# A change to a kernel

A Trainium2 kernel in raw Bass. Each change is traced through the code before it is run; then its result is given, and at the end why.

## The inputs

The reference program's inputs, by name, type and shape:

~~~text
x: float32 [6250, 128]
src: int32 [100000]
dst: int32 [100000]
edge_attr_16: float32 [100000, 16]
edge_attr_64: float32 [100000, 64]
edge_type_16: int32 [100000]
edge_weight: float32 [100000]
node_vec: float32 [6250]
L0_gnn_W_rel: float32 [3, 16, 128, 128]
L0_gnn_b_rel: float32 [3, 128]
L0_gnn_W_loop: float32 [3, 128, 128]
L0_gnn_W_gat: float32 [3, 128, 128]
L0_gnn_attn_l: float32 [3, 4, 32]
L0_gnn_attn_r: float32 [3, 4, 32]
L0_gnn_b_gat: float32 [3, 128]
L0_gnn_W_fuse: float32 [256, 128]
L0_gnn_b_fuse: float32 [128]
L0_gnn_W_gate: float32 [129, 128]
L0_gnn_b_gate: float32 [128]
L1_gnn_W1: float32 [128, 128]
L1_gnn_b1: float32 [128]
L1_gnn_g1: float32 [128]
L1_gnn_bt1: float32 [128]
L1_gnn_We1: float32 [256, 128]
L1_gnn_be1: float32 [128]
L1_gnn_We2: float32 [128, 1]
L1_gnn_be2: float32 [1]
L1_gnn_Wn1: float32 [128, 128]
L1_gnn_bn1: float32 [128]
L1_gnn_Wn2: float32 [128, 1]
L1_gnn_bn2: float32 [1]
L1_gnn_Wg: float32 [256, 128]
L1_gnn_bg: float32 [128]
L1_gnn_g2: float32 [128]
L1_gnn_bt2: float32 [128]
L2_gnn_W_lin: float32 [128, 128]
L2_gnn_W_edge: float32 [128, 16]
L2_gnn_att_src: float32 [1, 4, 32]
L2_gnn_att_dst: float32 [1, 4, 32]
L2_gnn_att_edge: float32 [1, 4, 32]
L2_gnn_bias: float32 [128]
L2_gnn_ln_gamma: float32 [128]
L2_gnn_ln_beta: float32 [128]
L3_gnn_Wt: float32 [1, 64]
L3_gnn_bt: float32 [64]
L3_gnn_Wq1: float32 [128, 128]
L3_gnn_bq1: float32 [128]
L3_gnn_Wk1: float32 [128, 128]
L3_gnn_bk1: float32 [128]
L3_gnn_Wv1: float32 [128, 128]
L3_gnn_bv1: float32 [128]
L3_gnn_We1: float32 [128, 128]
L3_gnn_Wskip1: float32 [128, 128]
L3_gnn_bskip1: float32 [128]
L3_gnn_Wq2: float32 [128, 128]
L3_gnn_bq2: float32 [128]
L3_gnn_Wk2: float32 [128, 128]
L3_gnn_bk2: float32 [128]
L3_gnn_Wv2: float32 [128, 128]
L3_gnn_bv2: float32 [128]
L3_gnn_We2: float32 [128, 128]
L3_gnn_Wskip2: float32 [128, 128]
L3_gnn_bskip2: float32 [128]
~~~

## The kernel

This version passes the check below. Parts that the changes do not touch are left out, as marked.

~~~python
from contextlib import ExitStack
import concourse.bass as bass
from concourse import mybir
F32 = mybir.dt.float32
BF16 = mybir.dt.bfloat16
I32 = mybir.dt.int32
U32 = mybir.dt.uint32
ALU = mybir.AluOpType
ACT = mybir.ActivationFunctionType
AX = mybir.AxisListType.X
P = 128
NODES, EDGES, D = 6250, 100000, 128
# ... lines 13 to 23 left out
GPS = 4
ST = GPS * GT
NGROUPS = (EDGES + NBINS * (GE - 1)) // GE
NSUPER = -(-NGROUPS // GPS)
# ... lines 28 to 34 left out
RING = 4
# ... lines 36 to 43 left out
class Chain:
    def __init__(self, engine, sem, start=0):
        self.engine, self.sem, self.start, self.n = engine, sem, start, 0
    def link(self, ins):
        ins.then_inc(self.sem, 1)
        self.n += 1
        self.engine.wait_ge(self.sem, self.start + self.n)
    def later(self, ins):
        ins.then_inc(self.sem, 1)
        self.n += 1
    def mark(self, ins):
        ins.then_inc(self.sem, 1)
        self.n += 1
        return self.n
    def until(self, mark):
        self.engine.wait_ge(self.sem, self.start + mark)
    def catch_up(self):
        if self.n:
            self.engine.wait_ge(self.sem, self.start + self.n)
    def end(self, per):
        assert self.n == per, self.n
def hold(engine, sem, value):
    if not isinstance(value, int) or value > 0:
        engine.wait_ge(sem, value)
def park(engine):
    engine.nop(nofuse=True)
# ... lines 70 to 98 left out
    def buffer(self, name, shape=(P, NB, D), dt=F32):
        return self.stack.enter_context(self.g.nc.sbuf_tensor(f"{self.name}_{name}", list(shape), dt))
    def gathers_before(self, slots=RING):
        before = list(self.g.seen)
# ... lines 103 to 105 left out
    def semaphore(self, name):
        self.used.append(self.stack.enter_context(self.g.nc.semaphore(f"{self.name}_{name}")))
        return self.used[-1]
# ... lines 109 to 111 left out
        ins = pe.transpose(g.bank[0][:, j * D:(j + 1) * D], src[:, j, :], g.ident[:, :])
# ... lines 113 to 158 left out
    rel = layer is not None
# ... lines 160 to 171 left out
        loaded, wflip, wkept = p.semaphore("weights_in"), p.semaphore("weight_flipped"), p.semaphore("weight_kept")
        tile_ready, flipped, kept = p.semaphore("tile_ready"), p.semaphore("flipped"), p.semaphore("kept")
        z_made, z_kept, rows_ready = p.semaphore("z_made"), p.semaphore("z_kept"), p.semaphore("rows_ready")
        dst_kept, rows_out, chain = p.semaphore("dst_kept"), p.semaphore("rows_out"), p.semaphore("chain")
        loop_made, loop_kept, score_in = p.semaphore("loop_made"), p.semaphore("loop_kept"), p.semaphore("score_in")
        rel_made, even_kept, odd_kept = p.semaphore("rel_made"), p.semaphore("even_kept"), p.semaphore("odd_kept")
# ... lines 178 to 323 left out
        rel, gat, hc = p.buffer("rel"), p.buffer("gat"), p.buffer("hc")
        relT, gatT, denom = p.buffer("relT"), p.buffer("gatT"), p.buffer("denom", (P, NB, HEADS))
        stat, square = p.buffer("stat", (P, 4, NB)), p.buffer("square")
        loaded, tile_ready, flipped, kept = (p.semaphore("weights_in"), p.semaphore("tile_ready"), p.semaphore("flipped"),
                                             p.semaphore("kept"))
        made, gate_in, gate_made, chain = (p.semaphore("product_made"), p.semaphore("gate_in"), p.semaphore("gate_made"),
                                           p.semaphore("chain"))
# ... lines 331 to 370 left out
                def step(t):
                    hold(act, made, M * t)
                    keep_flipped(act, g, relT, flipped, F * t + 1, kept)
                    keep_flipped(act, g, gatT, flipped, F * t + 2, kept)
                    if gated:
                        act.wait_ge(made, M * t + 1)
                        keep_flipped(act, g, relT, flipped, F * t + 3, kept)
                        act.wait_ge(gate_in, t + 1)
                        act.activation(flat(gat), flat(rel), ACT.Sigmoid).then_inc(gate_made, 1)
                    if last:
                        deviation(act, stat, variance_ready, t + 1, deviation_ready)
# ... lines 382 to 424 left out
        loaded, nv_zero, tile_ready, flipped, kept = (p.semaphore("weights_in"), p.semaphore("node_vec_cleared"),
                                                      p.semaphore("tile_ready"), p.semaphore("flipped"), p.semaphore("kept"))
        made, bank_read, rows_ready, rows_out, chain = (p.semaphore("product_made"), p.semaphore("product_read"),
                                                        p.semaphore("rows_ready"), p.semaphore("rows_out"),
                                                        p.semaphore("chain"))
# ... lines 430 to 445 left out
                def step(t):
                    sp.wait_ge(rows_ready, t + 1)
                    park(sp)
                    sp.wait_ge(a_kept, t + 1)
                    park(sp)
                    sp.dma_start(tab[:, bins_of(t), :], row[:, :, :]).then_inc(rows_out, 16)
# ... lines 452 to 456 left out
                def step(t):
                    hold(pe, kept, 2 * t)
                    flip(pe, g, cur, tile_ready, t + 1, flipped)
                    pe.wait_ge(kept, 2 * t + 1)
                    hold(pe, bank_read, 2 * t)
                    product(pe, g, 1, [(curT, w1[:, :])], made)
                    flip(pe, g, hc, h_ready, t + 1, flipped)
                    pe.wait_ge(kept, 2 * t + 2)
                    hold(pe, a_kept, t)
                    product(pe, g, 2, [(curT, we1[:, 0, :])], made)
                    product(pe, g, 3, [(curT, we1[:, 1, :])], made)
# ... lines 468 to 470 left out
                def step(t):
                    hold(act, made, 3 * t)
                    keep_flipped(act, g, curT, flipped, 2 * t + 1, kept)
                    deviation(act, stat, variance_ready, t + 1, deviation_ready)
                    act.wait_ge(made, 3 * t + 1)
                    keep_flipped(act, g, curT, flipped, 2 * t + 2, kept)
                    act.wait_ge(made, 3 * t + 2)
                    hold(act, rows_out, 16 * t)
                    act.activation(row[:, :, D:2 * D], bank_tiles(g, 2), ACT.Copy).then_inc(a_kept, 1)
# ... lines 480 to 517 left out
        gin, gate, square, stat = p.buffer("gin"), p.buffer("gate"), p.buffer("square"), p.buffer("stat", (P, 4, NB))
        loaded, tile_ready, flipped, kept = (p.semaphore("weights_in"), p.semaphore("tile_ready"), p.semaphore("flipped"),
                                             p.semaphore("kept"))
        made, gate_in, gate_made, chain = (p.semaphore("product_made"), p.semaphore("gate_in"), p.semaphore("gate_made"),
                                           p.semaphore("chain"))
# ... lines 523 to 533 left out
                def step(t):
                    hold(pe, kept, 2 * t)
                    flip(pe, g, hc, tile_ready, 2 * t + 1, flipped)
                    pe.wait_ge(kept, 2 * t + 1)
                    flip(pe, g, ag, tile_ready, 2 * t + 2, flipped)
                    pe.wait_ge(kept, 2 * t + 2)
                    hold(pe, gate_in, t)
                    product(pe, g, 1, [(hT, wg[:, 0, :]), (aT, wg[:, 1, :])], made)
# ... lines 542 to 544 left out
                def step(t):
                    hold(act, made, t)
                    keep_flipped(act, g, hT, flipped, 2 * t + 1, kept)
                    keep_flipped(act, g, aT, flipped, 2 * t + 2, kept)
                    act.wait_ge(gate_in, t + 1)
                    act.activation(flat(gate), flat(gin), ACT.Sigmoid).then_inc(gate_made, 1)
                    deviation(act, stat, variance_ready, 2 * t + 1, deviation_ready)
                    deviation(act, stat, variance_ready, 2 * t + 2, deviation_ready)
# ... lines 553 to 583 left out
        loaded, low_ready, low_made, chain = (p.semaphore("weights_in"), p.semaphore("low_ready"), p.semaphore("low_made"),
                                              p.semaphore("chain"))
# ... lines 586 to 594 left out
                def step(t):
                    deviation(act, stat, variance_ready, 2 * t + 1, deviation_ready)
                    act.wait_ge(low_ready, t + 1)
                    act.activation(flat(low), flat(low), ACT.Exp).then_inc(low_made, 1)
                    deviation(act, stat, variance_ready, 2 * t + 2, deviation_ready)
# ... lines 600 to 621 left out
def conv_sources(g, k, inp):
    a, nc = g.a, g.nc
    with Pass(g, f"source3{k}") as p:
# ... lines 625 to 628 left out
        loaded, tile_ready, flipped, kept = (p.semaphore("weights_in"), p.semaphore("tile_ready"), p.semaphore("flipped"),
                                             p.semaphore("kept"))
        made, taken, rows_ready, rows_out, chain = (p.semaphore("product_made"), p.semaphore("products_taken"),
                                                    p.semaphore("rows_ready"), p.semaphore("rows_out"), p.semaphore("chain"))
# ... lines 633 to 639 left out
                def step(t):
                    sp.wait_ge(rows_ready, t + 1)
                    park(sp)
                    sp.dma_start(tab[:, bins_of(t), :], row[:, :, :]).then_inc(rows_out, 16)
# ... lines 644 to 648 left out
                def step(t):
                    hold(pe, taken, t)
                    flip(pe, g, cur, tile_ready, t + 1, flipped)
                    pe.wait_ge(kept, t + 1)
                    for bank, n in ((1, "k"), (2, "v"), (3, "q"), (0, "skip")):
                        product(pe, g, bank, [(curT, w[n][:, :])], made)
# ... lines 655 to 657 left out
                def step(t):
                    hold(act, made, 4 * t)
                    keep_flipped(act, g, curT, flipped, t + 1, kept)
# ... lines 661 to 687 left out
def conv_close(g, last):
    nc = g.nc
    with Pass(g, f"close3{int(last)}") as p:
        y, square, stat = p.buffer("y"), p.buffer("square"), p.buffer("stat", (P, 4, NB))
        denom = p.buffer("denom", (P, NB, HEADS))
        chain, variance_ready, deviation_ready = (p.semaphore("chain"), p.semaphore("variance_ready"),
                                                  p.semaphore("deviation_ready"))
        written = p.semaphore("result_written")
        PER = ATTENDED_LINKS + (3 + NORM_LINKS if last else 1)
        with nc.Block() as block:
            if last:
# ... lines 699 to 702 left out
                def _(sp):
                    sp.wait_ge(chain, NSTEPS * PER)
                    full = (NBINS - 1) * P
                    sp.dma_start(g.out[0:full, :].rearrange("(b p) c -> p b c", p=P), g.x[:, 0:NBINS - 1, :]
                                 ).then_inc(written, 16)
                    sp.dma_start(g.out[full:NODES, :], g.x[0:LAST, NBINS - 1, :]).then_inc(written, 16)
                    sp.wait_ge(written, 32)
            @block.vector
            def _(v):
                def step(t):
                    d = Chain(v, chain, t * PER)
                    attended(v, d, g, t, y, denom)
                    skip = g.acc[:, bins_of(t), 0:D]
                    if last:
                        d.link(v.tensor_tensor(y[:, :, :], y[:, :, :], skip, ALU.add))
                        d.link(v.tensor_tensor(y[:, :, :], y[:, :, :], g.x[:, bins_of(t), :], ALU.add))
                        normalise(v, d, y, square, stat, variance_ready, deviation_ready, t + 1)
                        d.link(v.tensor_scalar(g.x[:, bins_of(t), :], y[:, :, :], 1.0, None, ALU.mult))
                    else:
                        d.link(v.tensor_tensor(g.h[:, bins_of(t), :], y[:, :, :], skip, ALU.add))
                    d.end(PER)
                steps(v, NSTEPS, step)
def superblocks(engine, step):
    def full(q, s):
        n, m = s + 2, s + 1
        step((q + n // RING, n % RING), (q + m // RING, m % RING), (q, s))
    step((0, 0), None, None)
    step((0, 1), (0, 0), None)
    for q in range((NSUPER - 2) // RING):
        for s in range(RING):
            full(q, s)
# ... lines 734 to 750 stand in the diff
    return (qs[0] + (qs[1] + 1) // RING, (qs[1] + 1) % RING)
def tiles_of(u):
    return bass.ds(u * ST, ST)
def load_bins(engine, g, u, first=0, count=GPS):
    at = g.bin_row[0:1, u * GPS + first:u * GPS + first + count]
    _, bins = g.nc.values_load_multi_w_load_instructions(
        at, engines=(engine.engine,), min_val=0, max_val=NBINS - 1,
        skip_runtime_bounds_check_because="the chip bounds every bin number by the last bin where it is made")
    return list(bins)
def make_onehot(v, g, u, onehot, onehot_made, place1=None):
    place1 = g.place1[:, :] if place1 is None else place1
    v.tensor_tensor(onehot[:, :, :], place1.unsqueeze(1).to_broadcast([P, ST, P]),
                    g.places[:, tiles_of(u)].unsqueeze(2).to_broadcast([P, ST, P]), ALU.is_equal
                    ).then_inc(onehot_made, 1)
def gather_rows(pool, g, table, index, ring, rows, ring_kept, sums_made, gathered):
    R, TURN, HALF = len(rows), 4 * RING, 2 * RING
    def fetch(q, half):
        turn, wide = q * 2 + half, HALF * ST
        if isinstance(turn, int):
            wide = min(wide, NTILES - turn * wide)
        pool.tensor_copy(ring[:, half * HALF * ST:half * HALF * ST + wide],
                         index[:, bass.ds(turn * (HALF * ST), wide)]).then_inc(ring_kept, 1)
        pool.wait_ge(ring_kept, turn + 1)
    def one(q, s):
        u = q * TURN + s
        hold(pool, sums_made, GPS * (u - R + 1))
# ... lines 777 to 779 left out
        for j in range(ST):
            pool.indirect_dma_start(out=rows[s % R][:, j, :], out_offset=None, in_=table,
                                    in_offset=bass.IndirectOffsetOnAxis(ap=ring[:, s * ST + j:s * ST + j + 1], axis=0)
                                    ).then_inc(gathered[s % R], 16)
# ... lines 784 to 790 left out
def attention_edges(g, name, table, index, scored_edges=False, conv=None):
    a, nc = g.a, g.nc
    Z = 0 if scored_edges else D
    W = Z + ZW
    A0 = 0 if conv is None and not scored_edges else Z
    ACC0 = D - Z + A0
    with Pass(g, name) as p:
        spare = g.h[:, :, :].rearrange("p b c -> p (b c)")
        rows = [spare[:, s * ST * W:(s + 1) * ST * W].rearrange("p (t c) -> p t c", c=W) for s in range(RING - 1)]
        rows.append(p.buffer("rows3", (P, ST, W))[:, :, :])
        ring = p.buffer("ring", (P, 4 * RING * ST), U32)
        onehot = [p.buffer(f"onehot{s}", (P, ST, P)) for s in range(RING)]
        if conv is None:
            flippedT = [p.buffer(f"onehotT{s}", (P, ST, P), BF16) for s in range(2)]
            narrow = p.buffer("narrow_onehot", (P, ST, P), BF16)
            narrow_made = p.semaphore("narrow_made")
        else:
            room = g.edge_score[:, :, :].rearrange("p t h -> p (t h)")
            flippedT = [p.buffer("onehotT0", (P, ST, P))[:, :, :],
                        room[:, 2 * ST * P:3 * ST * P].rearrange("p (t c) -> p t c", c=P)]
        score = [p.buffer(f"score{s}", (P, ST, HEADS)) for s in range(2)]
        arg, spread = p.buffer("arg", (P, ST, HEADS)), p.buffer("spread", (P, ST, HEADS))
# ... lines 813 to 817 left out
        gathered, seen = g.gathered, p.gathers_before()
        (ring_kept, onehot_made, onehot_flipped, flipped_kept, dst_spread, score_made, score_turned, rising_made, top_made,
         fall_made, top_turned, arg_made, weight_made, weight_kept, rate_made, factor_made, sums_scaled, rows_weighted, sums_made, sums_taken,
         chain, cleared) = (p.semaphore(n) for n in (
# ... lines 822 to 825 left out
        if conv is not None:
            w_e = p.buffer("w_e", (P, D))
            feat = room[:, 0:2 * ST * P].rearrange("p (s c) -> p s c", s=2)
            feat_in = [p.semaphore(f"feat_in{s}") for s in range(2)]
            w_in, half_ready, half_taken = p.semaphore("w_in"), p.semaphore("half_ready"), p.semaphore("half_taken")
        flip_b = g.bank[0]
        narrow_b, dst_b = flip_b[:, 0:512].bitcast(BF16), flip_b[:, 512:512 + 3 * ST * HEADS]
# ... lines 833 to 836 left out
        sum_b = [g.bank[2][:, 512:512 + W - A0], g.bank[3][:, 512:512 + W - A0], g.bank[3][:, 0:W - A0]]
# ... lines 838 to 841 left out
        with nc.Block() as block:
# ... lines 843 to 846 left out
            def _(sp):
                if conv is not None:
                    sp.dma_start(w_e[:, :], a[f"L3_gnn_We{conv}"]).then_inc(w_in, 16)
                def load(q, s):
                    u = q * 2 + s
                    if conv is not None:
                        hold(sp, half_ready, 2 * (u - 1))
                        park(sp)
                        sp.dma_start(feat[:, s, :], g.edge_feat[:, bass.ds(u * (ST * P), ST * P)]
                                     ).then_inc(feat_in[s], 16)
                    hold(sp, top_made, u - 1)
                    park(sp)
                    sp.dma_start(fresh[s][:, :], g.fresh_d[bass.ds(u * SLOTS_SB, SLOTS_SB + 1)].partition_broadcast(HEADS)
                                 ).then_inc(fresh_in[s], 16)
# ... lines 861 to 864 left out
            def _(pe):
                if conv is not None:
                    pe.wait_ge(w_in, 16)
                def flip_onehot(n):
# ... lines 869 to 874 left out
                    else:
                        pe.wait_ge(onehot_made, u + 1)
# ... lines 877 to 879 left out
                    ins.then_inc(onehot_flipped, 1)
                def spread_dst(n, bins):
                    u, s = number(n), n[1] % 2
                    pe.wait_ge(flipped_kept, u + 1)
# ... lines 884 to 888 left out
                    ins.then_inc(dst_spread, 1)
                def spread_half(n, half, bins):
                    u, s = number(n), n[1] % 2
                    if half == 0:
                        pe.wait_ge(flipped_kept, u + 1)
# ... lines 894 to 921 left out
                def sum_group(o, k):
# ... lines 923 to 1009 left out
                def onehot_ahead(n):
                    hold(v, sums_made, GPS * (number(n) - RING + 1))
                    make_onehot(v, g, number(n), onehot[n[1]], onehot_made, place_b if conv is None else None)
# ... lines 1013 to 1130 left out
        at = [i - d for d in range(depth)]
# ... lines 1132 to 1134 left out
def conv_edges(g, name, conv):
    a, nc = g.a, g.nc
    W = D + ZW
    with Pass(g, name) as p:
        spare = g.h[:, :, :].rearrange("p b c -> p (b c)")
        rows = [spare[:, s * ST * W:(s + 1) * ST * W].rearrange("p (t c) -> p t c", c=W) for s in range(RING - 1)]
        rows.append(p.buffer("rows3", (P, ST, W))[:, :, :])
        ring = p.buffer("ring", (P, 4 * RING * ST), U32)
        onehot = [p.buffer(f"onehot{s}", (P, ST * P)) for s in range(2)]
        room = g.edge_score[:, :, :].rearrange("p t h -> p (t h)")
        feat = [room[:, s * ST * P:(s + 1) * ST * P] for s in range(2)]
        onehotT = [p.buffer("onehotT0", (P, ST * P))[:, :], room[:, 2 * ST * P:3 * ST * P]]
# ... lines 1147 to 1157 left out
        gathered, seen = g.gathered, p.gathers_before()
# ... lines 1159 to 1175 left out
        sum_b = [g.bank[3][:, at:at + ZW] for at in (0, 256, 512, 768)]
# ... lines 1177 to 1180 left out
        with nc.Block() as block:
# ... lines 1182 to 1205 left out
                def step(p, n, m):
                    if p:
                        load_features(p)
                    if n:
                        load_marks(n)
                    if m:
                        load_onehot(m)
                stages(sp, step, 3)
            @block.tensor
            def _(pe):
# ... lines 1216 to 1258 left out
                def sum_group(o, k):
# ... lines 1260 to 1293 left out
            def _(act):
# ... lines 1295 to 1303 left out
                def step(p, n, m):
# ... lines 1305 to 1312 left out
                    act.activation(factor[s % 2][:, :], rate[s % 2][:, :], ACT.Identity,
                                   bias=g.cold[:, bass.ds(u, 1)], scale=g.hot[:, bass.ds(u, 1)]).then_inc(factor_made, 1)
# ... lines 1315 to 1322 left out
            def _(v):
# ... lines 1324 to 1335 left out
                def link(m):
                    u, s = number(m), m[1] % 2
                    v.wait_ge(line_made, u + 1)
                    v.tensor_tensor_scan(linked[:, 0:RUNS], line[s][:, 0:RUNS], line_b[:, 0:RUNS], -BIG, ALU.add, ALU.max)
                    v.tensor_tensor_scan(linked[:, LINE - 1:RUNS - 1:-1], line[s][:, :RUNS - 1:-1], line_b[:, :RUNS - 1:-1],
                                         -BIG, ALU.add, ALU.max).then_inc(linked_made, 1)
# ... lines 1342 to 1350 left out
                def convolve_half(n, half):
                    u, s = number(n), n[1]
                    if half == 0:
                        v.wait_ge(gathered[s], seen[s] + 16 * ST * (n[0] + 1))
# ... lines 1355 to 1377 left out
                def weigh_rows(m):
# ... lines 1379 to 1381 left out
                    v.tensor_tensor(zr, zr, weight_t.unsqueeze(3).to_broadcast([P, ST, HEADS, DH]), ALU.mult
                                    ).then_inc(rows_weighted, 1)
                def add_sums(o, k, bins):
                    u = number(o)
                    v.wait_ge(sums_made, GPS * u + k // 2 * 2 + 2)
# ... lines 1387 to 1390 left out
                    v.tensor_tensor(part, part, sum_b[k], ALU.add).then_inc(sums_taken, 1)
                def step(p, n, m, o):
# ... lines 1393 to 1396 left out
                    if o:
                        bins = load_bins(v, g, number(o))
# ... lines 1399 to 1416 left out
                stages(v, step, 4)
def plain_sums(g):
    return g.acc[:, :, :].rearrange("p b c -> p (b c)")[:, 0:NBINS * D].rearrange("p (b c) -> p b c", c=D)
def gated_edges(g):
    a, nc = g.a, g.nc
    W = 2 * D + 1
    with Pass(g, "edges1") as p:
        ring = p.buffer("ring", (P, 4 * RING * ST), U32)
        sums = plain_sums(g)
        spare = g.acc[:, :, :].rearrange("p b c -> p (b c)")[:, NBINS * D:]
# ... lines 1427 to 1433 stand in the diff
        feat = [p.buffer(f"feat{s}", (P, ST, P)) for s in range(2)]
        rel, relT = p.buffer("rel", (P, ST + 1)), p.buffer("relT", (ST + 1, P))
        angle_w = p.buffer("angle_w", (ST + 1, ST, 64))
        room = g.edge_score[:, :, :].rearrange("p t h -> p (t h)")
        featT = room[:, 0:2 * ST * P].rearrange("p (s c) -> p s c", s=2)
        turns, angle = (room[:, at:at + ST * 64] for at in (2 * ST * P, 2 * ST * P + ST * 64))
        gathered, seen = g.gathered, p.gathers_before()
# ... lines 1441 to 1457 stand in the diff
                gather_rows(pool, g, g.table1, g.src_idx, ring, rows, ring_kept,
                            sums_made, gathered)
            @block.sync
            def _(sp):
                load_row(sp, we2, a["L1_gnn_We2"].rearrange("k o -> (o k)"), loaded)
# ... lines 1463 to 1616 stand in the diff
                v.tensor_scalar(wt[:, :], wt[:, :], 1.0 / TWO_PI, None, ALU.mult)
                k.link(v.tensor_scalar(bt[:, :], bt[:, :], 1.0 / TWO_PI, 0.25, ALU.mult, ALU.add))
                k.link(v.tensor_tensor(angle_w[:, :, :], wt[0:ST + 1, :].unsqueeze(1).to_broadcast(wide),
# ... lines 1620 to 1679 stand in the diff
    ctx = ExitStack()
    with ctx:
        def sb(name, shape, dt=F32):
            return ctx.enter_context(nc.sbuf_tensor(name, shape, dt))
        def dram(name, shape, dt=F32):
            return nc.dram_tensor(name, shape, dt, kind="Internal").ap()
        counter = [0]
        def sem(name):
            counter[0] += 1
            return ctx.enter_context(nc.semaphore(f"{name}_{counter[0]}"))
        bank = [ctx.enter_context(nc.psum_tensor(f"bank{i}", [P, 1024], F32)) for i in range(4)]
        rec = dram("rec", [SLOTS, REC])
# ... lines 1692 to 1702 left out
        edge_feat = dram("edge_feat", [P, NTILES * P])
        score_d = dram("score_d", [P, NTILES * HEADS])
        onehot_d, flip_d = dram("onehot_d", [P, NTILES * P]), dram("flip_d", [P, NTILES * P])
        ident = sb("ident", [P, P])
        identb = sb("identb", [P, P], BF16)
        ones = sb("ones", [P, P])
        before = sb("before", [P, P])
# ... lines 1710 to 1715 left out
        acc = sb("acc", [P, NBINS, D + ZW])
# ... lines 1717 to 1721 left out
        rel_t = sb("rel_t", [P, NTILES])
# ... lines 1723 to 1727 left out
        with ExitStack() as ph:
# ... lines 1729 to 1735 left out
            with nc.Block() as block:
# ... lines 1737 to 1741 left out
                def _(sp):
                    full = (NBINS - 1) * P
# ... lines 1744 to 1746 left out
                    sp.dma_start(x[0:LAST, NBINS - 1, :], a["x"][full:NODES, :]).then_inc(counted, 16)
# ... lines 1748 to 1781 left out
        with ExitStack() as ph:
# ... lines 1783 to 1790 left out
            flippedT = region(12, 2)[:, 0:7 * P].rearrange("p (c q) -> p c q", q=P)
# ... lines 1792 to 1821 left out
            def make_hot(v, k, s, T):
                at = bass.ds(k * CH, T)
# ... lines 1824 to 1828 left out
            with nc.Block() as block:
                @block.sync
                def _(sp):
                    for t, name in ((dst_i, "dst"), (src_i, "src"), (type_i, "edge_type_16"), (weight, "edge_weight")):
                        sp.wait_ge(ends_made, 1)
                        sp.dma_start(t[:, 0:FULL], a[name][0:HEAD].rearrange("(p t) -> p t", p=P)).then_inc(lists_in, 16)
                        sp.dma_start(t[0:EDGES - HEAD, FULL:TILES], a[name][HEAD:EDGES].unsqueeze(1)).then_inc(lists_in, 16)
# ... lines 1836 to 2095 left out
                    def load(q, s):
                        k = q * 2 + s
                        hold(sp, taken, k - 1)
                        sp.dma_start(buf[:, s, :].rearrange("p (t r) -> p t r", t=CT),
                                     rv[:, bass.ds(k * CT, CT), :]).then_inc(records_in[s], 16)
# ... lines 2101 to 2246 left out
        g.nc, g.a, g.out, g.sem, g.bank, g.rec, g.edge_feat = nc, a, out, sem, bank, rec, edge_feat
        g.table0, g.table1, g.table2, g.table3 = table0, table1, table2, table3
        g.ident, g.identb, g.place1, g.ones = ident, identb, place1, ones
        g.x, g.h, g.acc, g.dst = x, h, acc, dst
        g.hot, g.cold, g.fresh_d = hot, cold, fresh_d
        g.marks_d, g.lines_d, g.pick, g.head_first, g.head_last = marks_d, lines_d, pick, head_first, head_last
        g.places, g.rel_t, g.edge_score, g.bin_row, g.tw_mean = places, rel_t, edge_score, bin_row, tw_mean
        g.onehot_d, g.flip_d = onehot_d, flip_d
        g.src_idx, g.score_d, g.seen = src_idx, score_d, [0] * RING
        g.gathered = [sem(f"gathered{s}") for s in range(RING)]
# ... lines 2257 to 2298 left out
~~~

## The check

Each version is built for the chip and then run in the instruction-level simulator with its race detector on. The run must end, and the outputs must be finite and agree with the reference within bounds. A version can fail by a data race, a semaphore race, a deadlock, NaN or inf, wrong values, a read of memory that it has not written, or a refusal by the build. The simulator fills memory that was never written with NaN and refuses most reads of bytes that still belong to an earlier tile.

## Change 1, to the kernel above

~~~diff
--- before.py
+++ after.py
@@ -734,17 +734,6 @@
     end = (NSUPER - 2) // RING
     step(None, (end, 1), (end, 0))
     step(None, None, (end, 1))
-def superblock_pairs(engine, step):
-    step((0, 0), None)
-    for s in range(RING):
-        step(after((0, s)), (0, s))
-    full = (NSUPER - 1) // RING
-    for q in range(1, full):
-        for s in range(RING):
-            step(after((q, s)), (q, s))
-    for s in range(NSUPER - 1 - RING * full):
-        step(after((full, s)), (full, s), s < NSUPER - 2 - RING * full)
-    step(None, (full, NSUPER - 1 - RING * full))
 def number(qs):
     return qs[0] * RING + qs[1]
 def after(qs):
@@ -1427,7 +1416,7 @@
         rows = [spare[:, s * ST * W:(s + 1) * ST * W].rearrange("p (t c) -> p t c", c=W) for s in range(RING - 1)]
         rows.append(p.buffer("rows3", (P, ST, W))[:, :, :])
         onehot = [p.buffer(f"onehot{s}", (P, ST, P)) for s in range(RING)]
-        flippedT = p.buffer("onehotT", (P, ST, P))
+        flippedT = [p.buffer(f"onehotT{s}", (P, ST, P)) for s in range(2)]
         we2, be2 = p.buffer("we2", (P, D)), p.buffer("be2", (P, 1))
         dot, gate = p.buffer("dot", (P, ST)), p.buffer("gate", (P, ST))
         wt, bt = p.buffer("wt", (P, 64)), p.buffer("bt", (P, 64))
@@ -1441,17 +1430,22 @@
         message_in = [p.semaphore(f"message_in{s}") for s in range(2)]
         feat_out = [p.semaphore(f"feat_out{s}") for s in range(2)]
         onehot_out = [p.semaphore(f"onehot_out{s}") for s in range(RING)]
-        flip_out = p.semaphore("flip_out")
+        flip_out = [p.semaphore(f"flip_out{s}") for s in range(2)]
         (ring_kept, onehot_made, onehot_flipped, flipped_kept, dst_spread, dst_taken, dot_made, gate_made, rows_weighted,
-         sums_made, sums_taken, chain, loaded, rel_made, rel_flipped, relT_kept, angle_ready, angle_made, cos_made,
-         feat_flipped, featT_kept) = (
+         sums_made, sums_taken, chain, loaded, rel_made, rel_flipped, relT_kept, angle_ready, turns_made, angle_made,
+         cos_made, feat_flipped, featT_kept, weighed) = (
              p.semaphore(n) for n in (
                  "ring_kept", "onehot_made", "onehot_flipped", "flipped_kept", "dst_spread", "dst_taken", "dot_made",
                  "gate_made", "rows_weighted", "sums_made", "sums_taken", "chain", "weights_in", "rel_made", "rel_flipped",
-                 "relT_kept", "angle_ready", "angle_made", "cos_made", "feat_flipped", "featT_kept"))
-        flip_b, dst_b, feat_b, sum_b = g.bank[0], g.bank[1], g.bank[2], [g.bank[3][:, 0:D], g.bank[3][:, 512:512 + D]]
-        angle_b, relT_b = dst_b[:, 0:ST * 64], dst_b[0:ST + 1, 512:512 + P]
+                 "relT_kept", "angle_ready", "turns_made", "angle_made", "cos_made", "feat_flipped", "featT_kept",
+                 "rows_dotted"))
+        flip_b, dst_b, feat_b = g.bank[0], g.bank[1], g.bank[2]
+        sum_b = [g.bank[3][:, at:at + D] for at in (0, D, 2 * D)]
+        relT_b, angle_b = g.bank[3][0:ST + 1, 3 * D:4 * D], g.bank[3][:, 512:512 + ST * 64]
         rec = g.rec.rearrange("(t p) r -> p t r", p=P)
+        def turns_of(engine, step):
+            for i in range(-2, NSUPER + 1):
+                step(*[u if 0 <= u < NSUPER else None for u in (i - 1, i, i + 1, i + 2)])
         with nc.Block() as block:
             @block.gpsimd
             def _(pool):
@@ -1463,154 +1457,131 @@
                 load_row(sp, be2, a["L1_gnn_be2"], loaded)
                 load_row(sp, wt, a["L3_gnn_Wt"].rearrange("o k -> (o k)"), loaded)
                 load_row(sp, bt, a["L3_gnn_bt"], loaded)
-                def load(q, s):
-                    u = q * RING + s
+                def load_message(u):
                     hold(sp, feat_flipped, u - 1)
                     park(sp)
-                    sp.dma_start(feat[s % 2][:, :, 64:128], rec[:, bass.ds(u * ST, ST), 0:64]
-                                 ).then_inc(message_in[s % 2], 16)
-                def store_onehot(q, s):
-                    u = q * RING + s
+                    sp.dma_start(feat[u % 2][:, :, 64:128], rec[:, u * ST:(u + 1) * ST, 0:64]
+                                 ).then_inc(message_in[u % 2], 16)
+                def store_onehot(u):
                     sp.wait_ge(flipped_kept, u + 1)
                     park(sp)
-                    sp.dma_start(g.onehot_d[:, bass.ds(u * (ST * P), ST * P)],
-                                 onehot[s][:, :, :].rearrange("p t c -> p (t c)")).then_inc(onehot_out[s], 16)
-                    sp.dma_start(g.flip_d[:, bass.ds(u * (ST * P), ST * P)],
-                                 flippedT[:, :, :].rearrange("p t c -> p (t c)")).then_inc(flip_out, 16)
-                def store(q, s):
-                    u = q * RING + s
+                    sp.dma_start(g.onehot_d[:, u * (ST * P):(u + 1) * (ST * P)],
+                                 onehot[u % RING][:, :, :].rearrange("p t c -> p (t c)")).then_inc(onehot_out[u % RING], 16)
+                    sp.dma_start(g.flip_d[:, u * (ST * P):(u + 1) * (ST * P)],
+                                 flippedT[u % 2][:, :, :].rearrange("p t c -> p (t c)")).then_inc(flip_out[u % 2], 16)
+                def store_features(u):
                     sp.wait_ge(featT_kept, u + 1)
                     park(sp)
-                    sp.dma_start(g.edge_feat[:, bass.ds(u * (ST * P), ST * P)], featT[:, s % 2, :]
-                                 ).then_inc(feat_out[s % 2], 16)
-                def turn(now, one_on, two_on):
-                    if one_on:
-                        store_onehot(*one_on)
-                    if two_on:
-                        load(*two_on)
-                    store(*now)
-                def further(q, s, n):
-                    return (q + (s + n) // RING, (s + n) % RING)
-                load(0, 0)
-                load(0, 1)
-                store_onehot(0, 0)
-                full = (NSUPER - 2) // RING
-                for s in range(RING):
-                    turn((0, s), further(0, s, 1), further(0, s, 2))
-                for q in range(1, full):
-                    for s in range(RING):
-                        turn((q, s), further(q, s, 1), further(q, s, 2))
-                for s in range(NSUPER - full * RING):
-                    left = NSUPER - full * RING - s
-                    turn((full, s), further(full, s, 1) if left > 1 else None, further(full, s, 2) if left > 2 else None)
+                    sp.dma_start(g.edge_feat[:, u * (ST * P):(u + 1) * (ST * P)], featT[:, u % 2, :]
+                                 ).then_inc(feat_out[u % 2], 16)
+                def step(o, n, f, b):
+                    if o is not None:
+                        store_features(o)
+                    if f is not None:
+                        load_message(f)
+                    if b is not None:
+                        store_onehot(b)
+                turns_of(sp, step)
                 for s in range(2):
                     sp.wait_ge(feat_out[s], 16 * NSUPER // 2)
+                    sp.wait_ge(flip_out[s], 16 * NSUPER // 2)
                 for s in range(RING):
                     sp.wait_ge(onehot_out[s], 16 * -(-(NSUPER - s) // RING))
-                sp.wait_ge(flip_out, 16 * NSUPER)
             @block.tensor
             def _(pe):
-                def flip_onehot(n):
-                    u = number(n)
-                    pe.wait_ge(onehot_made, u + 1)
-                    hold(pe, flipped_kept, u)
+                def flip_onehot(b):
+                    pe.wait_ge(onehot_made, b + 1)
+                    hold(pe, flipped_kept, b)
                     for j in range(ST):
-                        ins = pe.transpose(flip_b[:, j * P:(j + 1) * P], onehot[n[1]][:, j, :], g.ident[:, :])
+                        ins = pe.transpose(flip_b[:, j * P:(j + 1) * P], onehot[b % RING][:, j, :], g.ident[:, :])
                     ins.then_inc(onehot_flipped, 1)
-                def spread(n, bins):
-                    u = number(n)
-                    pe.wait_ge(flipped_kept, u + 1)
-                    hold(pe, angle_made, u)
+                def spread(f, bins):
+                    pe.wait_ge(flipped_kept, f + 1)
+                    hold(pe, dst_taken, f)
                     for j in range(ST):
-                        ins = pe.matmul(dst_b[:, j * P:(j + 1) * P], flippedT[:, j, :],
+                        ins = pe.matmul(dst_b[:, j * P:(j + 1) * P], flippedT[f % 2][:, j, :],
                                         g.dst[:, bass.ds(bins[j // GT], 1), :].rearrange("p b c -> p (b c)"),
                                         start=True, stop=True)
                     ins.then_inc(dst_spread, 1)
                 def turn_rel(n):
-                    u = number(n)
-                    pe.wait_ge(rel_made, u + 1)
-                    pe.wait_ge(dst_taken, u + 1)
+                    pe.wait_ge(rel_made, n + 1)
+                    hold(pe, relT_kept, n)
                     park(pe)
                     pe.transpose(relT_b, rel[:, :], g.ident[:, :]).then_inc(rel_flipped, 1)
                 def make_angle(n):
-                    pe.wait_ge(relT_kept, number(n) + 1)
+                    pe.wait_ge(relT_kept, n + 1)
+                    hold(pe, angle_made, n)
                     park(pe)
                     pe.matmul(angle_b, relT[:, :], angle_w[:, :, :].rearrange("p t k -> p (t k)"), start=True, stop=True
                               ).then_inc(angle_ready, 1)
                 def flip_features(o):
-                    u, s = number(o), o[1] % 2
-                    pe.wait_ge(cos_made, u + 1)
-                    pe.wait_ge(message_in[s], 16 * (o[0] * (RING // 2) + o[1] // 2 + 1))
-                    hold(pe, featT_kept, u)
+                    pe.wait_ge(cos_made, o + 1)
+                    pe.wait_ge(message_in[o % 2], 16 * (o // 2 + 1))
+                    hold(pe, featT_kept, o)
                     for j in range(ST):
-                        ins = pe.transpose(feat_b[:, j * P:(j + 1) * P], feat[s][:, j, :], g.ident[:, :])
+                        ins = pe.transpose(feat_b[:, j * P:(j + 1) * P], feat[o % 2][:, j, :], g.ident[:, :])
                     ins.then_inc(feat_flipped, 1)
                 def sum_group(o, k):
-                    u, s = number(o), o[1]
+                    group = GPS * o + k
                     if k == 0:
-                        pe.wait_ge(rows_weighted, u + 1)
-                    hold(pe, sums_taken, GPS * u + k - 1)
+                        pe.wait_ge(rows_weighted, o + 1)
+                    hold(pe, sums_taken, group - len(sum_b) + 1)
                     for j in range(k * GT, (k + 1) * GT):
-                        ins = pe.matmul(sum_b[k % 2], onehot[s][:, j, :], rows[s][:, j, 0:D],
+                        ins = pe.matmul(sum_b[group % len(sum_b)], onehot[o % RING][:, j, :], rows[o % RING][:, j, 0:D],
                                         start=j == k * GT, stop=j == (k + 1) * GT - 1)
                     ins.then_inc(sums_made, 1)
-                def step(n, o, more=True):
-                    if n:
-                        spread(n, load_bins(pe, g, number(n)))
-                    if o:
-                        sum_group(o, 0)
-                        sum_group(o, 1)
-                    if n:
+                def step(o, n, f, b):
+                    if n is not None:
                         turn_rel(n)
-                    if o:
+                    if o is not None:
                         flip_features(o)
-                    if n:
+                    if n is not None:
                         make_angle(n)
-                    if n and more:
-                        flip_onehot(after(n))
-                    if o:
-                        sum_group(o, 2)
-                        sum_group(o, 3)
-                flip_onehot((0, 0))
-                superblock_pairs(pe, step)
+                    if f is not None:
+                        bins = load_bins(pe, g, f)
+                    if o is not None:
+                        for k in range(GPS - 1):
+                            sum_group(o, k)
+                    if f is not None:
+                        spread(f, bins)
+                    if o is not None:
+                        sum_group(o, GPS - 1)
+                    if b is not None:
+                        flip_onehot(b)
+                turns_of(pe, step)
             @block.scalar
             def _(act):
                 act.wait_ge(loaded, 64)
-                def keep_onehot(n):
-                    u = number(n)
-                    act.wait_ge(onehot_flipped, u + 1)
-                    hold(act, dst_spread, u)
-                    hold(act, flip_out, 16 * u)
-                    act.activation(flippedT[:, :, :].rearrange("p t c -> p (t c)"), flip_b[:, :], ACT.Copy
+                def keep_onehot(b):
+                    act.wait_ge(onehot_flipped, b + 1)
+                    hold(act, dst_spread, b - 1)
+                    hold(act, flip_out[b % 2], 16 * (b // 2))
+                    act.activation(flippedT[b % 2][:, :, :].rearrange("p t c -> p (t c)"), flip_b[:, :], ACT.Copy
                                    ).then_inc(flipped_kept, 1)
-                def step(n, o, more=True):
-                    if n:
-                        u, s = number(n), n[1] % 2
-                        act.wait_ge(rel_flipped, u + 1)
-                        hold(act, angle_ready, u)
+                def step(o, n, f, b):
+                    if n is not None:
+                        act.wait_ge(rel_flipped, n + 1)
+                        hold(act, angle_ready, n)
                         act.activation(relT[:, :], relT_b, ACT.Copy).then_inc(relT_kept, 1)
-                    if o:
-                        w, r = number(o), o[1] % 2
-                        act.wait_ge(feat_flipped, w + 1)
-                        hold(act, feat_out[r], 16 * (o[0] * (RING // 2) + o[1] // 2))
-                        act.activation(featT[:, r, :], feat_b[:, :], ACT.Copy).then_inc(featT_kept, 1)
-                    if n:
-                        act.wait_ge(dot_made, u + 1)
-                        hold(act, rows_weighted, u)
+                    if o is not None:
+                        act.wait_ge(feat_flipped, o + 1)
+                        hold(act, feat_out[o % 2], 16 * (o // 2))
+                        act.activation(featT[:, o % 2, :], feat_b[:, :], ACT.Copy).then_inc(featT_kept, 1)
+                    if n is not None:
+                        act.wait_ge(dot_made, n + 1)
+                        hold(act, rows_weighted, n)
                         act.activation(gate[:, :], dot[:, :], ACT.Sigmoid, bias=be2[:, 0:1]).then_inc(gate_made, 1)
-                    if n and more:
-                        keep_onehot(after(n))
-                    if n:
-                        act.wait_ge(angle_made, u + 1)
-                        hold(act, feat_flipped, u - 1)
-                        act.activation(feat[s][:, :, 0:64], angle.rearrange("p (t k) -> p t k", t=ST), ACT.Sin,
+                    if b is not None:
+                        keep_onehot(b)
+                    if n is not None:
+                        act.wait_ge(angle_made, n + 1)
+                        hold(act, feat_flipped, n - 1)
+                        act.activation(feat[n % 2][:, :, 0:64], angle.rearrange("p (t k) -> p t k", t=ST), ACT.Sin,
                                        scale=UNDER_TWO_PI).then_inc(cos_made, 1)
-                keep_onehot((0, 0))
-                superblock_pairs(act, step)
+                turns_of(act, step)
             @block.vector
             def _(v):
                 v.wait_ge(loaded, 64)
-                L = 2
                 wide = [ST + 1, ST, 64]
                 k = Chain(v, chain)
                 v.memset(rel[:, ST:ST + 1], 1.0)
@@ -1620,60 +1591,73 @@
                                        g.ident[0:ST + 1, 0:ST].unsqueeze(2).to_broadcast(wide), ALU.mult))
                 k.link(v.scalar_tensor_tensor(angle_w[:, :, :], bt[0:ST + 1, :].unsqueeze(1).to_broadcast(wide),
                                               g.ident[0:ST + 1, ST:ST + 1], angle_w[:, :, :], ALU.mult, ALU.add))
-                def ahead(n):
-                    hold(v, sums_made, GPS * (number(n) - RING + 1))
-                    hold(v, onehot_out[n[1]], n[0] * 16)
-                    make_onehot(v, g, number(n), onehot[n[1]], onehot_made)
                 def take(o, k, bins):
-                    u = number(o)
-                    v.wait_ge(sums_made, GPS * u + k + 1)
-                    hold(v, sums_taken, GPS * u + k)
+                    v.wait_ge(sums_made, GPS * o + k + 1)
+                    hold(v, sums_taken, GPS * o + k)
                     acc = sums[:, bass.ds(bins[k], 1), :].rearrange("p b c -> p (b c)")
-                    v.tensor_tensor(acc, acc, sum_b[k % 2], ALU.add).then_inc(sums_taken, 1)
-                def step(n, o, more=True):
-                    if n:
-                        u, s = number(n), n[1]
-                        c = Chain(v, chain, u * L + 3)
-                        v.wait_ge(gathered[s], seen[s] + 16 * ST * (n[0] + 1))
-                        hold(v, rel_flipped, u)
-                        v.tensor_tensor(rel[:, 0:ST], rows[s][:, :, 2 * D], g.rel_t[:, tiles_of(u)], ALU.subtract
-                                        ).then_inc(rel_made, 1)
-                    if o:
-                        w, r = number(o), o[1]
-                        v.wait_ge(gate_made, w + 1)
-                        rh = rows[r][:, :, 0:D]
-                        v.tensor_tensor(rh, rh, gate[:, :].unsqueeze(2).to_broadcast([P, ST, D]), ALU.mult
-                                        ).then_inc(rows_weighted, 1)
-                        bins = load_bins(v, g, w)
-                    if n:
-                        v.wait_ge(dst_spread, u + 1)
-                        ra = rows[s][:, :, D:2 * D]
-                        v.tensor_tensor(ra, ra, dst_b[:, :].rearrange("p (t c) -> p t c", c=D), ALU.add
-                                        ).then_inc(dst_taken, 1)
-                    if o:
+                    v.tensor_tensor(acc, acc, sum_b[(GPS * o + k) % len(sum_b)], ALU.add).then_inc(sums_taken, 1)
+                def find_rel(n):
+                    v.wait_ge(gathered[n % RING], seen[n % RING] + 16 * ST * (n // RING + 1))
+                    hold(v, rel_flipped, n)
+                    v.tensor_tensor(rel[:, 0:ST], rows[n % RING][:, :, 2 * D], g.rel_t[:, n * ST:(n + 1) * ST], ALU.subtract
+                                    ).then_inc(rel_made, 1)
+                def weigh(o):
+                    v.wait_ge(gate_made, o + 1)
+                    rh = rows[o % RING][:, :, 0:D]
+                    v.tensor_tensor(rh, rh, gate[:, :].unsqueeze(2).to_broadcast([P, ST, D]), ALU.mult
+                                    ).then_inc(rows_weighted, 1)
+                def ends_of(n):
+                    return rows[n % RING][:, :, D:2 * D]
+                def add_dst(n):
+                    v.wait_ge(dst_spread, n + 1)
+                    v.tensor_tensor(ends_of(n), ends_of(n), dst_b[:, :].rearrange("p (t c) -> p t c", c=D), ALU.add
+                                    ).then_inc(dst_taken, 1)
+                def weigh_ends(n):
+                    v.wait_ge(dst_taken, n + 1)
+                    v.scalar_tensor_tensor(ends_of(n), ends_of(n), 0.0, we2[:, :].unsqueeze(1).to_broadcast([P, ST, D]),
+                                           ALU.max, ALU.mult).then_inc(weighed, 1)
+                def sum_ends(n):
+                    v.wait_ge(weighed, n + 1)
+                    hold(v, gate_made, n)
+                    v.tensor_reduce(dot[:, :], ends_of(n), AX, ALU.add).then_inc(dot_made, 1)
+                def onehot_ahead(b):
+                    hold(v, sums_made, GPS * (b - RING + 1))
+                    hold(v, onehot_out[b % RING], b // RING * 16)
+                    make_onehot(v, g, b, onehot[b % RING], onehot_made)
+                def find_turns(n):
+                    v.wait_ge(angle_ready, n + 1)
+                    v.tensor_scalar(turns, angle_b, 12582912.0, 12582912.0, ALU.add, ALU.subtract).then_inc(turns_made, 1)
+                def find_angle(n):
+                    v.wait_ge(turns_made, n + 1)
+                    hold(v, cos_made, n)
+                    v.tensor_tensor(angle, angle_b, turns, ALU.subtract).then_inc(angle_made, 1)
+                def step(o, n, f, b):
+                    if n is not None:
+                        find_rel(n)
+                    if o is not None:
+                        weigh(o)
+                        bins = load_bins(v, g, o)
+                    if n is not None:
+                        add_dst(n)
+                    if o is not None:
                         take(o, 0, bins)
-                    if n:
-                        v.wait_ge(dst_taken, u + 1)
-                        c.link(v.scalar_tensor_tensor(ra, ra, 0.0, we2[:, :].unsqueeze(1).to_broadcast([P, ST, D]),
-                                                      ALU.max, ALU.mult))
-                        hold(v, gate_made, u)
-                        v.tensor_reduce(dot[:, :], ra, AX, ALU.add).then_inc(dot_made, 1)
-                    if o:
+                    if n is not None:
+                        weigh_ends(n)
+                    if o is not None:
                         take(o, 1, bins)
-                    if n and more:
-                        ahead(after(n))
-                    if n:
-                        v.wait_ge(angle_ready, u + 1)
-                        c.link(v.tensor_scalar(turns, angle_b, 12582912.0, 12582912.0, ALU.add, ALU.subtract))
-                        hold(v, cos_made, u)
-                        v.tensor_tensor(angle, angle_b, turns, ALU.subtract).then_inc(angle_made, 1)
-                    if o:
+                    if n is not None:
+                        sum_ends(n)
+                    if b is not None:
+                        onehot_ahead(b)
+                    if n is not None:
+                        find_turns(n)
+                    if o is not None:
                         take(o, 2, bins)
+                    if n is not None:
+                        find_angle(n)
+                    if o is not None:
                         take(o, 3, bins)
-                    if n:
-                        c.end(L)
-                ahead((0, 0))
-                superblock_pairs(v, step)
+                turns_of(v, step)
 class Shared:
     pass
 def program(nc, a, out):
~~~

### Trace

1. Hunks in order.
 - `superblock_pairs` is removed.
 - `flippedT` becomes a list of two [P, ST, P] buffers.
 - `flip_out` becomes two semaphores; `turns_made` and `weighed` are new.
 - `sum_b` becomes three 128-column slots at 0, D and 2D of `g.bank[3]`. `relT_b` moves to columns 384:512 of it and `angle_b` to 512 onward.
 - `turns_of` drives `step(o, n, f, b)` with u = i-1, i, i+1, i+2.
 - The sync, tensor, scalar and vector programs are rewritten on plain integers. `Chain` remains for the set-up only.

2. Sizes. `flip_b[:, j * P:(j + 1) * P]` for j < ST fills [P, 1024], so ST = 8 and GT = 2. Taking NBINS as 49 for 6250 nodes and GE as GT * 128 = 256 (lines not printed), NGROUPS = 112495 // 256 = 439 and NSUPER = 110. The store waits `16 * NSUPER // 2` = 880 are then exact for 55 stores per parity. One added `onehotT` costs 8 * 128 * 4 = 4096 bytes per partition. The total cannot be formed from the printed lines.

3. Does the reordering deadlock? First trips:
 - i=-2 is step(None, None, None, 0): `onehot_ahead(0)`, flip, keep, store, with every hold at or below zero.
 - i=-1 has f=0, b=1: `spread(0)` needs flipped_kept 1, present; flip 1 needs onehot_made 2 and flipped_kept 1.
 - i=0 has n=0, f=1, b=2: `turn_rel(0)` needs rel_made 1; `make_angle(0)` needs relT_kept 1; `spread(1)` needs dst_taken 1, given by `add_dst(0)`, which needed only dst_spread 1. `keep_onehot(2)` needs dst_spread 1 and flip_out[0] 16, from the store of 0.
 - i=1 has o=0, n=1, f=2, b=3: `flip_features(0)` needs cos_made 1, from the scalar engine's previous turn. `weigh(0)` needs gate_made 1, also previous. Groups 0 to 2 need rows_weighted 1 and at most sums_taken 0. `spread(2)` needs dst_taken 2, which `add_dst(1)` gives before the first `take`. Group 3 needs sums_taken 1, from `take(0, 0)`. The scalar engine's gate for n=1 needs dot_made 2 and rows_weighted 1, both reachable.
 No cycle appears.

4. Middle and last trips. At i=2, `onehot_ahead(4)` needs sums_made 4 and onehot_out[0] 16, both from earlier turns; the features of o=1 need cos_made 2. At i=110 only o=109 remains: groups 436 to 439, `take` to sums_taken 440. Group 439 waits sums_taken 437, which `take(109, 0)` gives. The count closes.

5. Is `flippedT[b % 2]` overwritten too early? `hold(act, dst_spread, b - 1)` means the spread of b-2 has completed, and `hold(act, flip_out[b % 2], 16 * (b // 2))` means its store has landed: for b=2, 16 of parity 0; for b=5, 32 of parity 1. The Trainium skill's DMA page says that two DMAs in flight on one semaphore can meet a wait early. Here stores b and b-2 of one parity are not in flight together, because the keep of b waits for the store of b-2. The split closes this.

6. Same-engine vector reads after writes. `weigh_ends` waits `dst_taken, n + 1`, `sum_ends` waits `weighed, n + 1`, `find_angle` waits `turns_made, n + 1`. Each wait names the producer of the bytes. `weigh_ends` uses scalar 0.0 and two SBUF tensors; `find_angle` has one PSUM input. These operands are legal.

7. PSUM accesses outside the sums. `dst_b` is rewritten only after `dst_taken` f, which is the read of f-1. `flip_b` waits flipped_kept, `feat_b` waits featT_kept. `angle_b`, the upper half of `g.bank[3]`, is rewritten after `angle_made` n, the second and last reader. All are single producer and reader with a full handoff.

8. The sums. A `g.bank[i]` is [P, 1024] fp32, 4 KiB per partition, so two 2 KiB banks. Columns 0:512 of `g.bank[3]` are one bank. All three `sum_b` slots (0:128, 128:256, 256:384) and `relT_b` (384:512) share it. Before the change the two sums were at 0 and 512, in different banks. Does anything keep the tensor engine out of this bank while the vector engine reads it?

9. The tensor engine waits `hold(pe, sums_taken, group - len(sum_b) + 1)`: group 1 waits for -1 (no wait), group 2 for 0 (no wait), group 3 for 1. The vector engine's `take(0, 0)` waits `sums_made, 1` and reads columns 0:128. Groups 1 and 2 follow group 0 with no wait between, writing columns 128:384 on all 128 partitions. So `take(0, 0)` and the matmuls of group 1 or 2 touch one bank in every quadrant, with no semaphore between them in either direction. The bytes differ; the bank does not.

10. Could other waits order them by accident? `take(0, 0)` follows `add_dst(1)`, which waits dst_spread 2. That spread is issued in turn i=0, before all sums of turn i=1, so it orders nothing. `take` has no wait for a later group. Group 3 is clearer still: it waits sums_taken 1 and writes slot 0, while `take(0, 1)` reads slot 1 on `sums_made, 2` and `sums_taken, 1`. `spread(2)` in between waits dst_taken 2, which comes before both takes. Group 3 and `take(0, 1)` are released by the very same event. In a middle turn, o=10, group 43 waits sums_taken 41 while `take(10, 1)`, number 41, also becomes ready at 41. The pattern recurs each turn.

11. Does sharing a bank matter with disjoint columns? The Trainium skill's PSUM page states that a tensor-engine write and a vector read in one bank and quadrant at once raise a collision whether or not the bytes are the same, and that the hardware does not arbitrate. The printed code elsewhere heeds this: `conv_edges` places two sums per bank and its vector engine waits `GPS * u + k // 2 * 2 + 2`, until both sums of a pair are made. `attention_edges` gives each of three sums its own bank. The changed `take` has no such guard.

12. Accumulation and `relT_b`. Groups do not interleave on the tensor engine: each runs start to stop before the next, and finished sums keep their data when bits are cleared. `turn_rel` falls between groups. Its write waits rel_made n+1, from `find_rel(n)`, issued after the previous turn's `take(o, 3)` on the vector queue. The scalar read of `relT_b` precedes `make_angle`, hence the next sums. Values would be right by bytes, so only the concurrency is at fault.

13. Weighing. Counts, slots and progress close. The one finding is the unordered tensor-engine write and vector read in the lower bank of `g.bank[3]`, first at superblock 0 with groups 1 and 2 against `take(0, 0)`, and again with group 3 against `take(0, 1)`. The forecast is a PSUM bank conflict reported as a data race. The doubt left is whether the detector's granularity is the bank.

Verdict before the run: it fails with a data race (chance of passing: 14 in 100).

### Result

The version failed with a data race.

~~~text
PsumBankConflict: PSUM bank conflict (core 0): DVE READ(bank3) and the earlier PE WRITE(bank3) both use PSUM bank 6, partitions 0-31, and nothing orders them: the earlier instruction is PE instruction #19404 and engine DVE is only synchronized with PE instructions through #19400.
Prior Instruction I-95538 :  PE Matmult out=[dt.float32@bank3_set+256:[[1024, 128], [1, 128]]] in=[dt.float32@acc_set+7557:[[12740, 128], [1, 128]], dt.float32@edges1_onehot0_set+640:[[1024, 128], [1, 128]]] start_tensor_calc=False stop_tensor_calc=True tile_size=(128, 128) tile_position=(0, 0)  update:S[edges1_sums_made]++1
Current Instruction I-106523 : DVE TensorTensor out=[dt.float32@acc_set:R[DVE_tmp_106528][[12740, 128], [1, 128]]] in=[dt.float32@acc_set:R[DVE_tmp_106528][[12740, 128], [1, 128]], dt.float32@bank3_set:[[1024, 128], [1, 128]]] op=AluOpType.add  update:S[edges1_sums_taken]++1
~~~

## Trying a fix

Step 9 found this: PE #19404, `bank3_set+256`, `onehot0+640`, is group 2's last matmul; the DVE read at `bank3_set` is `take(0, 0)`, synchronized through #19400, group 0's last. With no bank spare, reads and writes must alternate in bank 6, `relT_b` included.

~~~diff
--- before.py
+++ after.py
@@ -1507,4 +1507,5 @@
                     pe.wait_ge(rel_made, n + 1)
                     hold(pe, relT_kept, n)
+                    hold(pe, sums_taken, GPS * (n - 1))
                     park(pe)
                     pe.transpose(relT_b, rel[:, :], g.ident[:, :]).then_inc(rel_flipped, 1)
@@ -1526,5 +1527,5 @@
                     if k == 0:
                         pe.wait_ge(rows_weighted, o + 1)
-                    hold(pe, sums_taken, group - len(sum_b) + 1)
+                    hold(pe, sums_taken, GPS * o + k // len(sum_b) * len(sum_b))
                     for j in range(k * GT, (k + 1) * GT):
                         ins = pe.matmul(sum_b[group % len(sum_b)], onehot[o % RING][:, j, :], rows[o % RING][:, j, 0:D],
@@ -1593,5 +1594,5 @@
                                               g.ident[0:ST + 1, ST:ST + 1], angle_w[:, :, :], ALU.mult, ALU.add))
                 def take(o, k, bins):
-                    v.wait_ge(sums_made, GPS * o + k + 1)
+                    v.wait_ge(sums_made, GPS * o + max(k + 1, len(sum_b)))
                     hold(v, sums_taken, GPS * o + k)
                     acc = sums[:, bass.ds(bins[k], 1), :].rearrange("p b c -> p (b c)")
~~~

Groups 0 to 2 are written together, read together, then group 3 is written and read; the next transpose or group 0 waits for that read. `make_angle` keeps the scalar read of `relT_b` before the sums. The new risk is deadlock: group 3 now waits for `take(o, 2)`, which needs `angle_ready` and earlier stores, all issued before it. No buffer is added. A second hidden race is the main remaining doubt. Chance of passing: 86 in 100.

The patched version passed the check.

The run confirms that the waits pass the check and that the progress feared for holds; the patched version was not run on a chip. It cures the conflict in both directions. It gives up the overlap of groups 1 and 2 with the takes of the groups before them, and of group 3 with `take(o, 1)` and `take(o, 2)`. Group 0 gives up nothing: it waits for `rows_weighted`, which `weigh(o)` raises after the previous turn's last take on the vector queue. The hold added in `turn_rel` was not tested alone: `rel_made` already comes after those takes on the vector queue. No other printed place needs mending.

## Why change 1 failed

The rule that decides the case is the PSUM page's in the Trainium skill: a tensor-engine write and a vector read must not overlap on one bank and quadrant, whatever the columns. Before the change each sum had a bank to itself, and `hold(pe, sums_taken, GPS * u + k - 1)` waited for its last read. A chip would be harmed wherever the accesses overlap: that page measures an error and wrong reads. Not run there.

The trace in hindsight. Steps 8 and 9 decided it, and step 13 named the first pair. The doubt about the detector's granularity is settled: it reports by bank and partitions 0-31. Step 2 rested on left-out lines for NBINS and GE, and formed no space total; nothing in the verdict depended on either. The first run stopped at the conflict, in the sums of superblock 0, so it could not test the rest of step 3 or step 4. The patched version ran to the end with more waits than they considered, which bears out that the turns close, and it was built with the added buffer.

To carry over. When PSUM accumulators are packed closer together, recompute which 2 KiB bank each slot falls in. Check that the writer's wait and the reader's wait cover every slot of that bank that shares a quadrant of partitions, not only the slot being reused.
